# A change to a kernel

A Trainium2 kernel in Tile for eight cores. Each change is traced through the code before it is run; then its result is given, and at the end why.

## The inputs

From the reference program:

~~~python
kernel_name = 'mk_recurrent_d1_jaxref_r8_7f5f96'
_drawn_inputs = setup_float32
def setup_float32(seed: int=0):
    np.random.seed(seed)
    _w = jnp.asarray
    def _L0_attn_setup():
        import jax, jax.numpy as jnp
        import numpy as np
        B, L, DM, H, N = (4, 512, 256, 32, 128)
        HD = DM // H
        key = jax.random.key(0)
        ks = jax.random.split(key, 6)
        x = jax.random.normal(ks[0], (B, L, DM), dtype=jnp.float32)
        Wx = jax.random.normal(ks[1], (DM, 2 * N + H), dtype=jnp.float32) * 0.02
        Wg = jax.random.normal(ks[2], (DM, DM), dtype=jnp.float32) * 0.02
        bg = jnp.zeros((DM,), dtype=jnp.float32)
        Wo = jax.random.normal(ks[3], (DM, DM), dtype=jnp.float32) * 0.02
        A = -1.0 + 0.1 * jax.random.normal(ks[4], (H, N), dtype=jnp.float32)
        Dp = jnp.ones((H,), dtype=jnp.float32)
        return {'x': x, 'Wx': Wx, 'Wg': Wg, 'bg': bg, 'Wo': Wo, 'A': A, 'Dp': Dp}
    _L0_attn_in = _L0_attn_setup()
    def _L0_ffn_setup():
        import jax, jax.numpy as jnp
        import numpy as np
        B, S, D_IN, D_OUT = (4, 256, 256, 256)
        EPS = 1e-10
        key = jax.random.key(0)
        kx, kw, kb = jax.random.split(key, 3)
        x = jax.random.normal(kx, (B, S, D_IN), dtype=jnp.float32)
        weight = jax.random.normal(kw, (D_OUT, D_IN), dtype=jnp.float32) * 0.02
        bias = jax.random.normal(kb, (D_OUT,), dtype=jnp.float32) * 0.02
        return {'x': x, 'weight': weight, 'bias': bias}
    _L0_ffn_in = _L0_ffn_setup()
    _d = {'L0_attn_x': _L0_attn_in['x'], 'L0_attn_Wx': _L0_attn_in['Wx'], 'L0_attn_Wg': _L0_attn_in['Wg'], 'L0_attn_bg': _L0_attn_in['bg'], 'L0_attn_Wo': _L0_attn_in['Wo'], 'L0_attn_A': _L0_attn_in['A'], 'L0_attn_Dp': _L0_attn_in['Dp'], 'L0_ffn_weight': _L0_ffn_in['weight'], 'L0_ffn_bias': _L0_ffn_in['bias']}
    _x0 = _d['L0_attn_x']
    _d['L0_attn_x'] = jax.random.normal(jax.random.fold_in(jax.random.key(0), 1), (2, 2048, 256), dtype=_x0.dtype)
    del _x0
    return _d
def setup_float32(seed=0):
    import zlib
    import numpy as np
    out = dict(_drawn_inputs(seed))
    spreads = {'L0_attn_bg': (0.0, 2.0), 'L0_attn_Dp': (1.0, 0.6)}
    factors = {'L0_attn_Wg': 4.275, 'L0_attn_A': 200.0, 'L0_ffn_bias': 7.047}
    for name, (base, spread) in spreads.items():
        noise = np.random.default_rng([zlib.crc32(name.encode()), seed]).standard_normal(out[name].shape)
        drawn = base * np.exp(spread * noise) if base else spread * noise
        out[name] = jnp.asarray(drawn.astype(out[name].dtype))
    for name, factor in factors.items():
        out[name] = (out[name] * factor).astype(out[name].dtype)
    return out
def setup_inputs():
    return {k: jnp.asarray(v).astype(jnp.bfloat16) for k, v in setup_float32(0).items()}
~~~

## The kernel

This version passes the check below. Lines that stand in the diff are not repeated here, as marked.

~~~python
# ... lines 1 to 231 stand in the diff
~~~

## The check

Each version is built for the chip and then run in the instruction-level simulator with its race detector on. The run must end, and the outputs must be finite and agree with the reference within bounds. A version can fail by a data race, a semaphore race, a deadlock, NaN or inf, wrong values, a read of memory that it has not written, or a refusal by the build. The simulator fills memory that was never written with NaN and refuses most reads of bytes that still belong to an earlier tile. Tile gives a tile its slot at its first write; tiles of one tag take their slots in the order in which the code first writes them, while other ready work may be reordered; a deadlock over slots is found when the kernel is built.

## Change 1, to the kernel above

~~~diff
--- before.py
+++ after.py
@@ -1,231 +1,432 @@
+import functools
 import concourse.bass as bass
 import concourse.tile as tile
 from concourse import mybir
 from concourse.masks import make_identity
-from concourse.kernels.custom_comms.mesh import tile_mesh_allgather_device, tile_mesh_alltoall_device
+from concourse.libnrt import PhysicalAddress, get_dma_mask_from_physical, logical_to_physical_core_id
+from concourse.kernels.custom_comms.operand import DstId, remote_transfer
 BF = mybir.dt.bfloat16
 F32 = mybir.dt.float32
 ALU = mybir.AluOpType
 ACT = mybir.ActivationFunctionType
 AX = mybir.AxisListType
+ENG = mybir.EngineType
 GROUPS = [list(range(8))]
+PHASES = [(0, 6), (6, 12), (12, 16)]
 def input_shard_spec():
     return {
         "L0_attn_x": ("core_a", None, None),
         "L0_attn_A": (("core_b", "hbm"), None),
     }
+@functools.cache
+def chip_plan(parity):
+    phys = [logical_to_physical_core_id(lg, parity, trn_type="TRN2") for lg in range(128)]
+    progs = {}
+    for lg, ps in enumerate(phys):
+        base = lg - lg % 8
+        progs[ps] = (lg % 8, tuple(phys[base:base + 8]))
+    return progs
+def engines(ps, pd, taken, n):
+    free = get_dma_mask_from_physical(ps, pd) & ~taken
+    mine = [e for e in range(16) if free >> e & 1][:n]
+    assert len(mine) == n
+    return sum(1 << e for e in mine)
 def kernel(tc, ins, outs):
     nc = tc.nc
     x, Wx, Wg, bg = ins["L0_attn_x"], ins["L0_attn_Wx"], ins["L0_attn_Wg"], ins["L0_attn_bg"]
     Wo, A, Dp = ins["L0_attn_Wo"], ins["L0_attn_A"], ins["L0_attn_Dp"]
     Wf, bf = ins["L0_ffn_weight"], ins["L0_ffn_bias"]
     out = outs[0]
-    T = 512
-    NC = 2048 // T
-    pid = nc.sync.partition_id()
-    q = pid % 4
-    b4 = nc.tensor.partition_id() // 4 * 4
+    q = nc.sync.partition_id() % 4
+    NT0 = PHASES[0][1]
+    def arms():
+        for arm in tc.SwitchCoreId([ENG.Pool], n=256):
+            ps = arm.pa.phys
+            rank, peers = chip_plan(arm.node_id_4 & 1)[ps]
+            yield ps, rank, peers
+    def xfer(pd, mask, sem, src, dst):
+        pa = PhysicalAddress.from_phys(pd)
+        return remote_transfer(dst_ids=[DstId(rid=pa.rid, pnc=pa.pnc)], dma_engine_mask=mask,
+                               remote_sem=sem.sem, src=src, dst=dst)
+    def group_send(cc, sem, src_of, dst_of):
+        for ps, rank, peers in arms():
+            taken, ts = 0, []
+            base = rank - rank % 4
+            for j in range(4):
+                m = engines(ps, peers[base + j], taken, 4)
+                taken |= m
+                ts.append(xfer(peers[base + j], m, sem, src_of(j), dst_of(rank % 4)))
+            cc.remote_dma_fused(ts)
+    def root_send(cc, sem, src, dst_of, acquire):
+        for ps, rank, peers in arms():
+            cc.remote_dma_fused([xfer(peers[0], engines(ps, peers[0], 0, 8), sem, src, dst_of(rank))])
+            if rank == 0:
+                cc.wait_inc(sem, 64, acquire=[acquire])
     with (
         tc.sbuf_pool(name="const", bufs=1) as cp,
         tc.sbuf_pool(name="work", bufs=2) as wp,
+        tc.sbuf_pool(name="ln", bufs=4) as lp,
         tc.sbuf_pool(name="a", bufs=3) as ap_,
         tc.psum_pool(name="pz", bufs=2) as pz,
         tc.psum_pool(name="py", bufs=1) as py,
         tc.psum_pool(name="pm", bufs=3) as pm,
     ):
-        xs = x[0, :, :]
-        xa = cp.tile([128, 16, 256], BF, name="xa")
-        xv = xs.rearrange("(t p) d -> p t d", p=128)
-        for c in range(4):
-            nc.sync.dma_start(out=xa[:, 4 * c:4 * c + 4, :], in_=xv[:, 4 * c:4 * c + 4, :])
-        wx = cp.tile([128, 2, 288], BF, name="wx")
-        nc.scalar.dma_start(out=wx[:], in_=Wx[:, :].rearrange("(k p) n -> p k n", p=128))
-        wdb = cp.tile([128, 2, 8], BF, name="wdb")
-        nc.sync.dma_start(out=wdb[:], in_=Wx[:, bass.ds(q * 8 + 256, 8)].rearrange("(k p) n -> p k n", p=128))
-        acol_bf = cp.tile([8, 128], BF, name="acol_bf")
-        nc.scalar.dma_start(out=acol_bf[:], in_=A[:, :])
-        xo = cp.tile([128, 4, 256], BF, name="xo")
-        for c in range(4):
-            nc.sync.dma_start(out=xo[:, c, :], in_=xs[bass.ds(q * 128 + c * 512, 128), :])
-        wg = cp.tile([128, 2, 256], BF, name="wg")
-        nc.scalar.dma_start(out=wg[:], in_=Wg[:, :].rearrange("(k p) n -> p k n", p=128))
-        wo = cp.tile([128, 2, 256], BF, name="wo")
-        nc.scalar.dma_start(out=wo[:], in_=Wo[:, :].rearrange("(k p) n -> p k n", p=128))
-        wf = cp.tile([128, 2, 256], BF, name="wf")
-        nc.scalar.dma_start(out=wf[:], in_=Wf[:, :].rearrange("(k p) n -> p k n", p=128))
-        bgc = cp.tile([128, 2], BF, name="bgc")
-        nc.gpsimd.dma_start(out=bgc[:], in_=bg[:].rearrange("(k p) -> p k", p=128))
-        bfr = cp.tile([1, 256], BF, name="bfr")
-        nc.scalar.dma_start(out=bfr[:], in_=bf[:].rearrange("(o n) -> o n", o=1))
-        dph = cp.tile([8, 4], BF, name="dph")
-        nc.gpsimd.dma_start(out=dph[:], in_=Dp[:].rearrange("(s j) -> j s", s=4))
-        ident = cp.tile([128, 128], BF, name="ident")
-        make_identity(nc, ident[:])
-        oh = cp.tile([128, 8, 8], BF, name="oh")
-        nc.vector.memset(oh[:], 0.0)
-        for h in range(8):
-            nc.vector.memset(oh[:, h, h:h + 1], 1.0)
-        ex = cp.tile([8, 4, 256], BF, name="ex")
-        nc.gpsimd.memset(ex[:], 1.0)
-        nc.gpsimd.affine_select(out=ex[:], in_=ex[:], compare_op=ALU.is_ge, fill=0.0, base=0,
-                                pattern=[[-64, 4], [1, 256]], channel_multiplier=-8)
-        nc.gpsimd.affine_select(out=ex[:], in_=ex[:], compare_op=ALU.is_ge, fill=0.0, base=7,
-                                pattern=[[64, 4], [-1, 256]], channel_multiplier=8)
-        ones_r = cp.tile([1, 128], BF, name="ones_r")
-        nc.vector.memset(ones_r[:], 1.0)
-        ones_f = cp.tile([128, 128], F32, name="ones_f")
-        nc.vector.memset(ones_f[:], 1.0)
-        acol = cp.tile([128, 8], F32, name="acol")
-        pt = pm.tile([128, 8], BF, name="m")
-        nc.tensor.transpose(pt[:], acol_bf[:], ident[:8, :8])
-        nc.vector.tensor_copy(acol[:], pt[:])
-        wh = cp.tile([128, 2, 8, 128], BF, name="wh")
-        for k in range(2):
-            nc.vector.tensor_tensor(
-                out=wh[:, k], in0=wx[:, k, 0:128].unsqueeze(1).to_broadcast([128, 8, 128]),
-                in1=wdb[:, k, :].unsqueeze(2).to_broadcast([128, 8, 128]), op=ALU.add)
-        xnT = cp.tile([128, 2, 2048], BF, name="xnT")
-        xoT = cp.tile([128, 2, 512], BF, name="xoT")
-        eps = cp.tile([128, 1], F32, name="eps")
-        nc.vector.memset(eps[:], 1e-5)
-        def norm(src, nt, dstT):
-            st = wp.tile([128, 4, 6], F32, name="st")
-            mv = wp.tile([128, 4, 2], F32, name="mv")
-            for t in range(nt):
-                nc.vector.bn_stats(out=st[:, t, :], in_=src[:, t, :])
-                nc.vector.bn_aggr(out=mv[:, t, :], in_=st[:, t, :])
-            rs = wp.tile([128, 4], F32, name="rs")
-            nc.scalar.activation(rs[:, :nt], mv[:, :nt, 1], ACT.Sqrt, bias=eps[:], scale=1.0)
-            nc.vector.reciprocal(rs[:, :nt], rs[:, :nt])
-            for t in range(nt):
-                xh = wp.tile([128, 256], BF, name="xh")
-                nc.vector.tensor_scalar(out=xh[:], in0=src[:, t, :], scalar1=mv[:, t, 0:1], scalar2=rs[:, t:t + 1],
-                                        op0=ALU.subtract, op1=ALU.mult)
+        xg = cp.tile([128, 4, 3, 2, 128], BF, name="xg")
+        yin0 = cp.tile([32, 3, 128], BF, name="yin0")
+        yin1 = cp.tile([32, 1, 128], BF, name="yin1")
+        ev0 = cp.tile([128, 8, 3, 256], BF, name="ev0")
+        ev1 = cp.tile([128, 8, 1, 256], BF, name="ev1")
+        nc.vector.memset(ev0[:, 0:4], 0.0)
+        nc.gpsimd.memset(ev0[:, 4:8], 0.0)
+        nc.gpsimd.memset(ev1[:], 0.0)
+        with (
+            tc.collective(replica_groups=GROUPS, sems=5,
+                          shared_outs=[xg[:], yin0[:], yin1[:], ev0[:], ev1[:]]) as cc,
+            tc.manual_schedule(engines={ENG.PE, ENG.Activation, ENG.DVE, ENG.Pool, ENG.SP}),
+        ):
+            xs = x[0, :, :]
+            xa = cp.tile([128, NT0, 256], BF, name="xa")
+            xv = xs.rearrange("(t p) d -> p t d", p=128)
+            wx = cp.tile([128, 2, 288], BF, name="wx")
+            wdb = cp.tile([128, 2, 8], BF, name="wdb")
+            acol_bf = cp.tile([8, 128], BF, name="acol_bf")
+            xo = cp.tile([128, 4, 256], BF, name="xo")
+            wg = cp.tile([128, 2, 256], BF, name="wg")
+            wo = cp.tile([128, 2, 256], BF, name="wo")
+            wf = cp.tile([128, 2, 256], BF, name="wf")
+            bgc = cp.tile([128, 2], BF, name="bgc")
+            bfr = cp.tile([1, 256], BF, name="bfr")
+            dpr = cp.tile([32, 1], BF, name="dpr")
+            nc.scalar.dma_start(out=xa[:, 0:2, :], in_=xv[:, 0:2, :])
+            nc.scalar.dma_start(out=wx[:], in_=Wx[:, :].rearrange("(k p) n -> p k n", p=128))
+            nc.sync.dma_start(out=wdb[:], in_=Wx[:, bass.ds(q * 8 + 256, 8)].rearrange("(k p) n -> p k n", p=128))
+            nc.scalar.dma_start(out=xa[:, 2:NT0, :], in_=xv[:, 2:NT0, :])
+            nc.scalar.dma_start(out=acol_bf[:], in_=A[:, :])
+            nc.sync.dma_start(out=xo[:], in_=xs.rearrange("(c s p) d -> s p c d", s=4, p=128)[bass.ds(q, 1)]
+                              .rearrange("o p c d -> (o p) c d"))
+            nc.sync.dma_start(out=wg[:], in_=Wg[:, :].rearrange("(k p) n -> p k n", p=128))
+            nc.sync.dma_start(out=wo[:], in_=Wo[:, :].rearrange("(k p) n -> p k n", p=128))
+            nc.sync.dma_start(out=wf[:], in_=Wf[:, :].rearrange("(k p) n -> p k n", p=128))
+            nc.sync.dma_start(out=bgc[:], in_=bg[:].rearrange("(k p) -> p k", p=128))
+            nc.sync.dma_start(out=bfr[:], in_=bf[:].rearrange("(o n) -> o n", o=1))
+            nc.sync.dma_start(out=dpr[:], in_=Dp[:].rearrange("(s o) -> s o", o=1))
+            ident = cp.tile([128, 128], BF, name="ident")
+            make_identity(nc, ident[:])
+            junk = cp.tile([128, 512], BF, name="junk")
+            nc.vector.memset(junk[:], 0.0)
+            ones_r = cp.tile([1, 128], BF, name="ones_r")
+            nc.vector.memset(ones_r[:], 1.0)
+            ones_f = cp.tile([128, 128], F32, name="ones_f")
+            nc.vector.memset(ones_f[:], 1.0)
+            mhalf = cp.tile([128, 2], F32, name="mhalf")
+            nc.vector.memset(mhalf[:], -0.5)
+            for _ in range(8):
+                pj = pm.tile([128, 512], F32, name="m")
+                nc.tensor.matmul(pj[:], lhsT=junk[:, 0:128], rhs=junk[:], start=True, stop=True)
+            se = cp.tile([128, 8], BF, name="se")
+            msk = cp.tile([128, 16], BF, name="msk")
+            with nc.allow_low_precision("sums of one 1 and zeros"):
+                nc.vector.tensor_reduce(out=se[:], in_=ident[:].rearrange("p (t h) -> p h t", h=8), axis=AX.X, op=ALU.add)
+                nc.vector.tensor_reduce(out=msk[:], in_=ident[:].rearrange("p (t h) -> p t h", h=8), axis=AX.X, op=ALU.add)
+            def ln_stats(srcs):
+                n = len(srcs)
+                st = lp.tile([128, 2, 6], F32, name="st")
+                mv = lp.tile([128, 2, 2], F32, name="mv")
+                rs = lp.tile([128, 2], F32, name="rs")
+                for i, s in enumerate(srcs):
+                    nc.vector.bn_stats(out=st[:, i, :], in_=s)
+                for i in range(n):
+                    nc.vector.bn_aggr(out=mv[:, i, :], in_=st[:, i, :])
+                nc.vector.tensor_scalar(out=rs[:, :n], in0=mv[:, :n, 1], scalar1=1e-5, scalar2=None, op0=ALU.add)
+                nc.gpsimd.tensor_tensor(out=rs[:, :n], in0=rs[:, :n], in1=mhalf[:, :n], op=ALU.pow)
+                return srcs, mv, rs
+            def ln_norm(stats):
+                pts = []
+                for i, s in enumerate(stats[0]):
+                    _, mv, rs = stats
+                    xh = lp.tile([128, 256], BF, name="xh")
+                    nc.vector.tensor_scalar(out=xh[:], in0=s, scalar1=mv[:, i, 0:1], scalar2=rs[:, i:i + 1],
+                                            op0=ALU.subtract, op1=ALU.mult)
+                    pt = pm.tile([128, 2, 128], BF, name="m")
+                    for k in range(2):
+                        nc.tensor.transpose(pt[:, k, :], xh[:, 128 * k:128 * k + 128], ident[:])
+                    pts.append(pt)
+                return pts
+            def ln_evac(pts, dsts):
+                for pt, dst in zip(pts, dsts):
+                    nc.vector.tensor_copy(dst, pt[:])
+            x0T = cp.tile([128, NT0, 2, 128], BF, name="x0T")
+            xoT = cp.tile([128, 4, 2, 128], BF, name="xoT")
+            def xt(t, n, k):
+                if t + n <= NT0:
+                    return x0T[:, t:t + n, k, :]
+                c, s = t // 4, t % 4
+                assert s + n <= 4 and t >= NT0
+                return xg[:, s:s + n, c - 1, k, :]
+            wh = cp.tile([128, 2, 8, 128], BF, name="wh")
+            def wh_add(eng, k, h0, h1):
+                eng.tensor_tensor(out=wh[:, k, h0:h1], in0=wx[:, k, 0:128].unsqueeze(1).to_broadcast([128, h1 - h0, 128]),
+                                  in1=wdb[:, k, h0:h1].unsqueeze(2).to_broadcast([128, h1 - h0, 128]), op=ALU.add)
+            dT = [None] * 3
+            d2T = [None] * 3
+            hsT = [None] * 3
+            for p, (lo, hi) in enumerate(PHASES):
+                n = (hi - lo) * 128
+                dT[p] = cp.tile([128, 8, n], BF, name=f"d{p}")
+                d2T[p] = cp.tile([128, 8, n], BF, name=f"dd{p}")
+                hsT[p] = cp.tile([128, n, 8], BF, name=f"hs{p}")
+            def z0(t):
+                z = pz.tile([128, 8, 128], F32, name="z")
+                for h in range(8):
+                    for k in range(2):
+                        nc.tensor.matmul(z[:, h, :], lhsT=wh[:, k, h, :], rhs=x0T[:, t, k, :], start=(k == 0), stop=(k == 1))
+                nc.scalar.activation(dT[0][:, :, 128 * t:128 * t + 128], z[:], ACT.Softplus)
+            def pair(t):
+                return ln_stats([xa[:, t, :], xa[:, t + 1, :]])
+            def sq0(t):
+                dd = dT[0][:, :, 128 * t:128 * t + 128]
+                nc.gpsimd.tensor_tensor(out=d2T[0][:, :, 128 * t:128 * t + 128], in0=dd, in1=dd, op=ALU.mult)
+            s0 = pair(0)
+            s2 = pair(2)
+            pts = ln_norm(s0)
+            wh_add(nc.gpsimd, 1, 0, 4)
+            wh_add(nc.vector, 0, 0, 8)
+            ln_evac(pts, [x0T[:, 0], x0T[:, 1]])
+            wh_add(nc.vector, 1, 4, 8)
+            z0(0)
+            z0(1)
+            pts = ln_norm(s2)
+            s4 = pair(4)
+            ln_evac(pts, [x0T[:, 2], x0T[:, 3]])
+            pts = ln_norm(s4)
+            z0(2)
+            z0(3)
+            ln_evac(pts, [x0T[:, 4], x0T[:, 5]])
+            sq0(0)
+            so12 = ln_stats([xo[:, 1, :], xo[:, 2, :]])
+            so30 = ln_stats([xo[:, 3, :], xo[:, 0, :]])
+            sq0(1)
+            z0(4)
+            z0(5)
+            acol = cp.tile([128, 8], F32, name="acol")
+            pt = pm.tile([128, 8], BF, name="m")
+            nc.tensor.transpose(pt[:], acol_bf[:], ident[:8, :8])
+            nc.vector.tensor_copy(acol[:], pt[:])
+            cT = cp.tile([128, 2048], BF, name="cT")
+            def c_proj(t, n):
+                pc = pm.tile([128, 512], F32, name="m")
+                for k in range(2):
+                    nc.tensor.matmul(pc[:, :128 * n], lhsT=wx[:, k, 128:256], rhs=xt(t, n, k), start=(k == 0), stop=(k == 1))
+                nc.scalar.activation(cT[:, 128 * t:128 * t + 128 * n], pc[:, :128 * n], ACT.Copy)
+            def expo(p, h):
+                n = (PHASES[p][1] - PHASES[p][0]) * 128
+                a = ap_.tile([128, 768], F32, name="a")
+                nc.scalar.activation(a[:, :n], dT[p][:, h, :], ACT.Exp, scale=acol[:, h:h + 1])
+                return a
+            def scan(p, h, a):
+                n = (PHASES[p][1] - PHASES[p][0]) * 128
+                init = 0.0 if p == 0 else hsT[p - 1][:, hsT[p - 1].shape[1] - 1, h:h + 1]
+                nc.vector.tensor_tensor_scan(out=hsT[p][:, :, h], data0=a[:, :n], data1=d2T[p][:, h, :], initial=init,
+                                             op0=ALU.mult, op1=ALU.add)
+            def sq(eng, p, h, lo, hi):
+                dd = dT[p][:, h, lo:hi]
+                eng.tensor_tensor(out=d2T[p][:, h, lo:hi], in0=dd, in1=dd, op=ALU.mult)
+            yT = cp.tile([8, 4, 4, 128], BF, name="yT")
+            def y_groups(p, t, n):
+                lo = PHASES[p][0]
+                pyc = py.tile([128, 512], F32, name="yc")
+                for g in range(8 * n):
+                    o = (t - lo) * 128 + 16 * g
+                    nc.tensor.matmul(pyc[:, 16 * g:16 * g + 16], lhsT=hsT[p][:, o:o + 16, :].rearrange("p t h -> p (t h)"),
+                                     rhs=cT[:, 128 * t + 16 * g:128 * t + 16 * g + 16], start=True, stop=True)
+                return pyc
+            def y_sum(pyc, t, n):
+                ym = wp.tile([128, 512], BF, name="ym")
+                nc.vector.tensor_tensor(out=ym[:, :128 * n].rearrange("p (g t) -> p g t", t=16),
+                                        in0=pyc[:, :128 * n].rearrange("p (g t) -> p g t", t=16),
+                                        in1=msk[:].unsqueeze(1).to_broadcast([128, 8 * n, 16]), op=ALU.mult)
+                ys = pm.tile([8, 512], F32, name="m")
+                nc.tensor.matmul(ys[:, :128 * n], lhsT=se[:], rhs=ym[:, :128 * n], start=True, stop=True)
+                s = t % 4
+                nc.scalar.activation(yT[:, s:s + n, t // 4, :], ys[:, :128 * n].rearrange("p (s l) -> p s l", l=128), ACT.Copy)
+            avs = [expo(0, 0), expo(0, 1)]
+            pts = ln_norm(so12)
+            ln_evac(pts, [xoT[:, 1], xoT[:, 2]])
+            sq(nc.vector, 0, 0, 256, 768)
+            pts = ln_norm(so30)
+            scan(0, 0, avs[0])
+            ln_evac(pts, [xoT[:, 3], xoT[:, 0]])
+            sq(nc.vector, 0, 1, 256, 768)
+            for h in range(3, 8):
+                sq(nc.gpsimd, 0, h, 256, 768)
+                if h == 4:
+                    group_send(cc, cc.sems[0], lambda j: xoT[:, 1:4].rearrange("p c k l -> p (c k l)"),
+                               lambda r: xg[:, r].rearrange("p c k l -> p (c k l)"))
+            cc.wait_inc(cc.sems[0], 16, acquire=[xg[:]])
+            scan(0, 1, avs[1])
+            sq(nc.vector, 0, 2, 256, 768)
+            for h in range(2, 8):
+                scan(0, h, expo(0, h))
+            c_proj(0, 4)
+            c_proj(4, 2)
+            def soft(p):
+                lo, hi = PHASES[p]
+                for hh in range(2):
+                    for t in range(lo, hi, 2):
+                        z = pz.tile([128, 4, 256], F32, name="z")
+                        for i in range(4):
+                            for k in range(2):
+                                nc.tensor.matmul(z[:, i, :], lhsT=wh[:, k, 4 * hh + i, :], rhs=xt(t, 2, k),
+                                                 start=(k == 0), stop=(k == 1))
+                        o = (t - lo) * 128
+                        nc.scalar.activation(dT[p][:, 4 * hh:4 * hh + 4, o:o + 256], z[:], ACT.Softplus)
+            soft(1)
+            n1 = (PHASES[1][1] - PHASES[1][0]) * 128
+            for h in range(8):
+                sq(nc.gpsimd, 1, h, 0, n1)
+            pyc = y_groups(0, 0, 4)
+            for h in range(8):
+                scan(1, h, expo(1, h))
+                if h == 0:
+                    y_sum(pyc, 0, 4)
+                    pyc = y_groups(0, 4, 2)
+                if h == 2:
+                    y_sum(pyc, 4, 2)
+            c_proj(6, 2)
+            c_proj(8, 4)
+            red = cp.tile([128, 1], F32, name="red")
+            sc = cp.tile([128, 4], F32, name="sc")
+            shalf = cp.tile([128, 1], F32, name="shalf")
+            rsc = cp.tile([128, 1], F32, name="rsc")
+            wtn = cp.tile([128, 2, 256], BF, name="wtn")
+            wtm = cp.tile([128, 2, 256], BF, name="wtm")
+            wtT = cp.tile([128, 2, 256], BF, name="wtT")
+            bq = cp.tile([1, 256], F32, name="bq")
+            bhi = cp.tile([1, 256], BF, name="bhi")
+            blo = cp.tile([1, 256], BF, name="blo")
+            bgh = cp.tile([128, 2], F32, name="bgh")
+            ex = cp.tile([32, 256], BF, name="ex")
+            dg = cp.tile([128, 2, 128], BF, name="dg")
+            dpc = cp.tile([128, 2], F32, name="dpc")
+            gT = cp.tile([128, 4, 2, 128], BF, name="gT")
+            g = cp.tile([128, 4, 256], BF, name="g")
+            ob = cp.tile([128, 4, 256], BF, name="ob")
+            soft(2)
+            n2 = (PHASES[2][1] - PHASES[2][0]) * 128
+            for h in range(3):
+                sq(nc.gpsimd, 2, h, 0, n2)
+            nc.gpsimd.memset(ex[:], 1.0)
+            nc.gpsimd.affine_select(out=ex[:], in_=ex[:], compare_op=ALU.is_ge, fill=0.0, base=0,
+                                    pattern=[[1, 256]], channel_multiplier=-8)
+            nc.gpsimd.affine_select(out=ex[:], in_=ex[:], compare_op=ALU.is_ge, fill=0.0, base=7,
+                                    pattern=[[-1, 256]], channel_multiplier=8)
+            for h in range(3, 8):
+                sq(nc.gpsimd, 2, h, 0, n2)
+            nc.vector.tensor_reduce(out=red[:], in_=wf[:].rearrange("p k n -> p (k n)"), axis=AX.X, op=ALU.add,
+                                    apply_absolute_value=True)
+            psc = pm.tile([128, 1], F32, name="m")
+            nc.tensor.matmul(psc[:], lhsT=ones_f[:], rhs=red[:], start=True, stop=True)
+            scan(2, 0, expo(2, 0))
+            nc.vector.tensor_scalar(out=sc[:, 0:1], in0=psc[:], scalar1=1.0 / 65536, scalar2=None, op0=ALU.mult)
+            nc.vector.tensor_scalar(out=sc[:, 1:2], in0=sc[:, 0:1], scalar1=1e-10, scalar2=0.5, op0=ALU.add, op1=ALU.mult)
+            nc.vector.tensor_scalar(out=sc[:, 2:3], in0=sc[:, 1:2], scalar1=-1.0, scalar2=None, op0=ALU.mult)
+            nc.vector.tensor_scalar(out=sc[:, 3:4], in0=sc[:, 0:1], scalar1=0.25, scalar2=None, op0=ALU.mult)
+            nc.vector.tensor_scalar(out=shalf[:], in0=sc[:, 0:1], scalar1=0.5, scalar2=None, op0=ALU.mult)
+            nc.vector.reciprocal(rsc[:], sc[:, 0:1])
+            nc.vector.tensor_scalar(out=wtn[:], in0=wf[:], scalar1=sc[:, 1:2], scalar2=None, op0=ALU.is_gt)
+            nc.vector.tensor_scalar(out=wtm[:], in0=wf[:], scalar1=sc[:, 2:3], scalar2=None, op0=ALU.is_lt)
+            nc.vector.tensor_tensor(out=wtn[:], in0=wtn[:], in1=wtm[:], op=ALU.subtract)
+            nc.vector.tensor_scalar(out=bq[:], in0=bfr[:], scalar1=rsc[0:1, :], scalar2=None, op0=ALU.mult)
+            nc.vector.tensor_copy(bhi[:], bq[:])
+            nc.vector.tensor_tensor(out=blo[:], in0=bq[:], in1=bhi[:], op=ALU.subtract)
+            nc.vector.tensor_scalar(out=bgh[:], in0=bgc[:], scalar1=0.5, scalar2=None, op0=ALU.mult)
+            pyc = y_groups(1, 6, 2)
+            y_sum(pyc, 6, 2)
+            pyc = y_groups(1, 8, 4)
+            scan(2, 1, expo(2, 1))
+            y_sum(pyc, 8, 4)
+            group_send(cc, cc.sems[1], lambda j: yT[:, j, 0:3, :].rearrange("p c l -> p (c l)"),
+                       lambda r: yin0[8 * r:8 * r + 8].rearrange("p c l -> p (c l)"))
+            cc.wait_inc(cc.sems[1], 16, acquire=[yin0[:]])
+            pwt = []
+            for ki in range(2):
                 ptt = pm.tile([128, 2, 128], BF, name="m")
+                for ko in range(2):
+                    nc.tensor.transpose(ptt[:, ko, :], wtn[:, ko, 128 * ki:128 * ki + 128], ident[:])
+                pwt.append(ptt)
+            pd = pm.tile([128, 2], F32, name="m")
+            for k in range(2):
+                nc.tensor.matmul(pd[:, k:k + 1], lhsT=ex[:, 128 * k:128 * k + 128], rhs=dpr[:], start=True, stop=True)
+            scan(2, 2, expo(2, 2))
+            for ki in range(2):
+                nc.vector.tensor_copy(wtT[:, ki, :], pwt[ki][:].rearrange("p k n -> p (k n)"))
+            nc.vector.tensor_copy(dpc[:], pd[:])
+            for k in range(2):
+                nc.vector.tensor_scalar(out=dg[:, k, :], in0=ident[:], scalar1=dpc[:, k:k + 1], scalar2=None, op0=ALU.mult)
+            avs = [expo(2, h) for h in range(3, 6)]
+            scan(2, 3, avs[0])
+            avs += [expo(2, 6)]
+            scan(2, 4, avs[1])
+            avs += [expo(2, 7)]
+            c_proj(12, 4)
+            for m in range(2):
+                pg = pm.tile([128, 512], F32, name="m")
                 for k in range(2):
-                    nc.tensor.transpose(ptt[:, k, :], xh[:, 128 * k:128 * k + 128], ident[:])
-                nc.vector.tensor_copy(dstT[:, :, 128 * t:128 * t + 128], ptt[:])
-        for c in range(4):
-            norm(xa[:, 4 * c:4 * c + 4, :], 4, xnT[:, :, 512 * c:512 * c + 512])
-        norm(xo[:], 4, xoT[:])
-        cT = cp.tile([128, 2048], BF, name="cT")
-        for c in range(4):
-            pc = pm.tile([128, 512], F32, name="m")
-            for k in range(2):
-                nc.tensor.matmul(pc[:], lhsT=wx[:, k, 128:256], rhs=xnT[:, k, 512 * c:512 * c + 512],
-                                 start=(k == 0), stop=(k == 1))
-            nc.vector.tensor_copy(cT[:, 512 * c:512 * c + 512], pc[:])
-        red = cp.tile([128, 1], F32, name="red")
-        nc.vector.tensor_reduce(out=red[:], in_=wf[:].rearrange("p k n -> p (k n)"), axis=AX.X, op=ALU.add,
-                                apply_absolute_value=True)
-        psc = pm.tile([128, 1], F32, name="m")
-        nc.tensor.matmul(psc[:], lhsT=ones_f[:], rhs=red[:], start=True, stop=True)
-        sc = cp.tile([128, 4], F32, name="sc")
-        nc.vector.tensor_scalar(out=sc[:, 0:1], in0=psc[:], scalar1=1.0 / 65536, scalar2=None, op0=ALU.mult)
-        nc.vector.tensor_scalar(out=sc[:, 1:2], in0=sc[:, 0:1], scalar1=1e-10, scalar2=0.5, op0=ALU.add, op1=ALU.mult)
-        nc.vector.tensor_scalar(out=sc[:, 2:3], in0=sc[:, 1:2], scalar1=-1.0, scalar2=None, op0=ALU.mult)
-        nc.vector.tensor_scalar(out=sc[:, 3:4], in0=sc[:, 0:1], scalar1=0.25, scalar2=None, op0=ALU.mult)
-        shalf = cp.tile([128, 1], F32, name="shalf")
-        nc.vector.tensor_scalar(out=shalf[:], in0=sc[:, 0:1], scalar1=0.5, scalar2=None, op0=ALU.mult)
-        rsc = cp.tile([128, 1], F32, name="rsc")
-        nc.vector.reciprocal(rsc[:], sc[:, 0:1])
-        wtn = cp.tile([128, 2, 256], BF, name="wtn")
-        wtm = cp.tile([128, 2, 256], BF, name="wtm")
-        nc.vector.tensor_scalar(out=wtn[:], in0=wf[:], scalar1=sc[:, 1:2], scalar2=None, op0=ALU.is_gt)
-        nc.vector.tensor_scalar(out=wtm[:], in0=wf[:], scalar1=sc[:, 2:3], scalar2=None, op0=ALU.is_lt)
-        nc.vector.tensor_tensor(out=wtn[:], in0=wtn[:], in1=wtm[:], op=ALU.subtract)
-        wtT = cp.tile([128, 2, 256], BF, name="wtT")
-        for ki in range(2):
-            ptt = pm.tile([128, 2, 128], BF, name="m")
-            for ko in range(2):
-                nc.tensor.transpose(ptt[:, ko, :], wtn[:, ko, 128 * ki:128 * ki + 128], ident[:])
-            nc.vector.tensor_copy(wtT[:, ki, :], ptt[:].rearrange("p k n -> p (k n)"))
-        bq = cp.tile([1, 256], F32, name="bq")
-        nc.vector.tensor_scalar(out=bq[:], in0=bfr[:], scalar1=rsc[0:1, :], scalar2=None, op0=ALU.mult)
-        bhi = cp.tile([1, 256], BF, name="bhi")
-        nc.vector.tensor_copy(bhi[:], bq[:])
-        blo = cp.tile([1, 256], BF, name="blo")
-        nc.vector.tensor_tensor(out=blo[:], in0=bq[:], in1=bhi[:], op=ALU.subtract)
-        bgh = cp.tile([128, 2], F32, name="bgh")
-        nc.vector.tensor_scalar(out=bgh[:], in0=bgc[:], scalar1=0.5, scalar2=None, op0=ALU.mult)
-        dg = cp.tile([128, 2, 128], BF, name="dg")
-        pd = pm.tile([128, 2], F32, name="m")
-        for k in range(2):
-            for s in range(4):
-                nc.tensor.matmul(pd[:, k:k + 1], lhsT=ex[:, s, 128 * k:128 * k + 128], rhs=dph[:, s:s + 1],
-                                 start=(s == 0), stop=(s == 3))
-        dpc = cp.tile([128, 2], F32, name="dpc")
-        nc.vector.tensor_copy(dpc[:], pd[:])
-        for k in range(2):
-            nc.vector.tensor_scalar(out=dg[:, k, :], in0=ident[:], scalar1=dpc[:, k:k + 1], scalar2=None, op0=ALU.mult)
-        gT = cp.tile([128, 2, 512], BF, name="gT")
-        for m in range(2):
-            pg = pm.tile([128, 512], F32, name="m")
-            for k in range(2):
-                nc.tensor.matmul(pg[:], lhsT=wg[:, k, 128 * m:128 * m + 128], rhs=xoT[:, k, :], start=(k == 0), stop=(k == 1))
-            nc.scalar.activation(gT[:, m, :], pg[:], ACT.Tanh, bias=bgh[:, m:m + 1], scale=0.5)
-        g = cp.tile([128, 4, 256], BF, name="g")
-        for c in range(4):
-            pf = pm.tile([128, 256], F32, name="m")
-            for k in range(2):
-                nc.tensor.matmul(pf[:], lhsT=xoT[:, k, 128 * c:128 * c + 128], rhs=wtT[:, k, :], start=(k == 0), stop=False)
-            nc.tensor.matmul(pf[:], lhsT=ones_r[:], rhs=bhi[:], start=False, stop=False)
-            nc.tensor.matmul(pf[:], lhsT=ones_r[:], rhs=blo[:], start=False, stop=True)
-            th = wp.tile([128, 256], F32, name="th")
-            nc.scalar.activation(th[:], pf[:], ACT.Tanh, scale=shalf[:])
-            nc.vector.scalar_tensor_tensor(out=g[:, c, :], in0=th[:], scalar=1.0, in1=pf[:], op0=ALU.add, op1=ALU.mult)
-        carry = cp.tile([128, 8], F32, name="carry")
-        nc.vector.memset(carry[:], 0.0)
-        yout = cp.tile([8, 8, 512], BF, name="yout")
-        for c in range(NC):
-            d = wp.tile([128, 8, T], BF, name="d")
-            d2 = wp.tile([128, 8, T], BF, name="d2")
-            for h2 in range(4):
-                z = pz.tile([128, 2, T], F32, name="z")
-                for i in range(2):
-                    for k in range(2):
-                        nc.tensor.matmul(z[:, i, :], lhsT=wh[:, k, 2 * h2 + i, :], rhs=xnT[:, k, T * c:T * c + T],
-                                         start=(k == 0), stop=(k == 1))
-                nc.scalar.activation(d[:, 2 * h2:2 * h2 + 2, :], z[:], ACT.Softplus)
-                nc.gpsimd.tensor_tensor(out=d2[:, 2 * h2:2 * h2 + 2, :], in0=d[:, 2 * h2:2 * h2 + 2, :],
-                                        in1=d[:, 2 * h2:2 * h2 + 2, :], op=ALU.mult)
-            yp = py.tile([8, T], F32, name="yp")
-            for h in range(8):
-                a = ap_.tile([128, T], F32, name="a")
-                nc.scalar.activation(a[:], d[:, h, :], ACT.Exp, scale=acol[:, h:h + 1])
-                hs = ap_.tile([128, T], BF, name="hs")
-                nc.vector.tensor_tensor_scan(out=hs[:], data0=a[:], data1=d2[:, h, :], initial=carry[:, h:h + 1],
-                                             op0=ALU.mult, op1=ALU.add)
-                nc.gpsimd.tensor_copy(carry[:, h:h + 1], hs[:, T - 1:T])
-                pr = ap_.tile([128, T], BF, name="pr")
-                nc.vector.tensor_tensor(out=pr[:], in0=hs[:], in1=cT[:, T * c:T * c + T], op=ALU.mult)
-                nc.tensor.matmul(yp[:], lhsT=oh[:, h, :], rhs=pr[:], start=(h == 0), stop=(h == 7))
-            for half in range(2):
-                nc.vector.tensor_copy(yout[:, 4 * half:4 * half + 4, 128 * c:128 * c + 128],
-                                      yp[:].rearrange("p (s f) -> p s f", s=4))
-        yin = cp.tile([8, 8, 512], BF, name="yin")
-        tile_mesh_alltoall_device(tc, yin[:], yout[:], replica_groups=GROUPS)
-        ob = cp.tile([128, 1024], BF, name="ob")
-        for c in range(4):
-            pyh = pm.tile([128, 2, 128], F32, name="m")
-            for m in range(2):
-                nc.tensor.matmul(pyh[:, m, :], lhsT=dg[:, m, :], rhs=xoT[:, m, 128 * c:128 * c + 128], start=True, stop=False)
-                for s in range(4):
-                    nc.tensor.matmul(pyh[:, m, :], lhsT=ex[:, s, 128 * m:128 * m + 128],
-                                     rhs=yin[:, bass.ds(b4 + s, 1), 128 * c:128 * c + 128].rearrange("p o f -> p (o f)"),
-                                     start=False, stop=(s == 3))
-            yf = wp.tile([128, 2, 128], BF, name="yf")
-            nc.vector.scalar_tensor_tensor(out=yf[:], in0=gT[:, :, 128 * c:128 * c + 128], scalar=1.0, in1=pyh[:],
-                                           op0=ALU.add, op1=ALU.mult)
-            ps = pm.tile([128, 256], F32, name="m")
-            for k in range(2):
-                nc.tensor.matmul(ps[:], lhsT=yf[:, k, :], rhs=wo[:, k, :], start=(k == 0), stop=(k == 1))
-            t1 = wp.tile([128, 256], F32, name="t1")
-            nc.vector.scalar_tensor_tensor(out=t1[:], in0=ps[:], scalar=sc[:, 3:4], in1=g[:, c, :], op0=ALU.mult, op1=ALU.mult)
-            nc.vector.tensor_tensor(out=ob[:, 256 * c:256 * c + 256], in0=t1[:], in1=xo[:, c, :], op=ALU.add)
-        every = cp.tile([128, 8, 1024], BF, name="every")
-        tile_mesh_allgather_device(tc, every[:], ob[:], "R p f -> S p R f", replica_groups=GROUPS)
-        for r in range(8):
-            ov = out[r // 4].rearrange("(c s p) d -> s p c d", s=4, p=128)
-            eng = nc.sync if r % 2 else nc.scalar
-            eng.dma_start(out=ov[r % 4], in_=every[:, r, :].rearrange("p (c d) -> p c d", c=4))
+                    nc.tensor.matmul(pg[:], lhsT=wg[:, k, 128 * m:128 * m + 128], rhs=xoT[:, :, k, :], start=(k == 0), stop=(k == 1))
+                nc.scalar.activation(gT[:, :, m, :], pg[:].rearrange("p (c l) -> p c l", l=128), ACT.Tanh,
+                                     bias=bgh[:, m:m + 1], scale=0.5)
+            pend = []
+            for c in range(4):
+                pf = pm.tile([128, 256], F32, name="m")
+                for k in range(2):
+                    nc.tensor.matmul(pf[:], lhsT=xoT[:, c, k, :], rhs=wtT[:, k, :], start=(k == 0), stop=False)
+                nc.tensor.matmul(pf[:], lhsT=ones_r[:], rhs=bhi[:], start=False, stop=False)
+                nc.tensor.matmul(pf[:], lhsT=ones_r[:], rhs=blo[:], start=False, stop=True)
+                th = lp.tile([128, 256], F32, name="th")
+                nc.scalar.activation(th[:], pf[:], ACT.Tanh, scale=shalf[:])
+                pend.append((th, pf))
+                if c == 1:
+                    scan(2, 5, avs[2])
+                if c >= 1:
+                    th, pf_ = pend[c - 1]
+                    nc.vector.scalar_tensor_tensor(out=g[:, c - 1, :], in0=th[:], scalar=1.0, in1=pf_[:], op0=ALU.add, op1=ALU.mult)
+            scan(2, 6, avs[3])
+            th, pf_ = pend[3]
+            nc.vector.scalar_tensor_tensor(out=g[:, 3, :], in0=th[:], scalar=1.0, in1=pf_[:], op0=ALU.add, op1=ALU.mult)
+            def final_gate(c, yin, i):
+                pyh = pm.tile([128, 2, 128], F32, name="m")
+                for m in range(2):
+                    nc.tensor.matmul(pyh[:, m, :], lhsT=dg[:, m, :], rhs=xoT[:, c, m, :], start=True, stop=False)
+                    nc.tensor.matmul(pyh[:, m, :], lhsT=ex[:, 128 * m:128 * m + 128], rhs=yin[:, i, :], start=False, stop=True)
+                yf = lp.tile([128, 2, 128], BF, name="yf")
+                nc.vector.scalar_tensor_tensor(out=yf[:], in0=gT[:, c], scalar=1.0, in1=pyh[:], op0=ALU.add, op1=ALU.mult)
+                ps = pm.tile([128, 256], F32, name="m")
+                for k in range(2):
+                    nc.tensor.matmul(ps[:], lhsT=yf[:, k, :], rhs=wo[:, k, :], start=(k == 0), stop=(k == 1))
+                return ps
+            def final_add(c, ps, eng):
+                t1 = lp.tile([128, 256], F32, name="t1")
+                nc.vector.scalar_tensor_tensor(out=t1[:], in0=ps[:], scalar=sc[:, 3:4], in1=g[:, c, :], op0=ALU.mult, op1=ALU.mult)
+                eng.tensor_tensor(out=ob[:, c, :], in0=t1[:], in1=xo[:, c, :], op=ALU.add)
+            pss = [final_gate(c, yin0, c) for c in range(2)]
+            scan(2, 7, avs[4])
+            for c in range(2):
+                final_add(c, pss[c], nc.gpsimd)
+            ps = final_gate(2, yin0, 2)
+            final_add(2, ps, nc.gpsimd)
+            pyc = y_groups(2, 12, 4)
+            y_sum(pyc, 12, 4)
+            group_send(cc, cc.sems[2], lambda j: yT[:, j, 3, :], lambda r: yin1[8 * r:8 * r + 8, 0, :])
+            cc.wait_inc(cc.sems[2], 16, acquire=[yin1[:]])
+            root_send(cc, cc.sems[3], ob[:, 0:3].rearrange("p c d -> p (c d)"),
+                      lambda r: ev0[:, r].rearrange("p c d -> p (c d)"), ev0[:])
+            ps = final_gate(3, yin1, 0)
+            final_add(3, ps, nc.vector)
+            root_send(cc, cc.sems[4], ob[:, 3], lambda r: ev1[:, r, 0], ev1[:])
+            for b in range(2):
+                for c in range(3):
+                    ov = out[b, 512 * c:512 * c + 512, :].rearrange("(s p) d -> p s d", p=128)
+                    nc.sync.dma_start(out=ov, in_=ev0[:, 4 * b:4 * b + 4, c, :])
+            for b in range(2):
+                ov = out[b, 1536:2048, :].rearrange("(s p) d -> p s d", p=128)
+                (nc.sync if b else nc.scalar).dma_start(out=ov, in_=ev1[:, 4 * b:4 * b + 4, 0, :])
~~~

### Trace

1. The hunks, in the diff's order.
- Imports and helpers: the mesh collectives are replaced by `remote_transfer`, `chip_plan`, `engines` and `PHASES = [(0, 6), (6, 12), (12, 16)]`.
- `arms`, `xfer`, `group_send` and `root_send` are new, with semaphores `cc.sems[0..4]`.
- Pools: `lp` (4 buffers) is added; `pz`, `py` and `pm` keep 2, 1 and 3.
- Shared tiles `xg`, `yin0`, `yin1`, `ev0`, `ev1`; zeros go into `ev0` and `ev1`.
- A manual schedule on five engines, so program order rules each engine.
- The layer norm uses `pow` on GpSimd; only 6 tiles are local, the rest come through `xg`.
- The scan runs in three phases, with `hsT`, and a grouped matmul with mask `msk` and sum `se`.
- The gate, ternary weights and final stage are interleaved; the output goes out from `ev0` and `ev1`.

2. Semaphore counts. `group_send` gives each of 4 destinations 4 DMA engines. A receiver gets 4 senders times 4 engines = 16, its own send included, if each engine posts one increment; `cc.wait_inc(cc.sems[0], 16, ...)` agrees. In `root_send`, 8 senders times 8 engines = 64, and the wait is 64. Each semaphore has one round, so later increments cannot meet an earlier wait. `sems=5` covers indices 0 to 4. That `engines` finds enough bits on each route depends on an imported function, not printed.

3. Does `xg` hold the tile that `xt` names? Sender r has `xo[:, c]` = token tile 4c+r and sends `xoT[:, 1:4]` into `xg[:, r]`. For t=6, n=2: c=1, s=2, giving `xg[:, 2:4, 0]` = tiles 6, 7. For t=8, n=4: c=2, s=0, giving tiles 8 to 11. For t=14: c=3, s=2, tiles 14, 15. t=4, n=2 gives 6 <= 6, hence local. The indexing is right, and `acquire=[xg[:]]` makes PE readers follow the wait.

4. Is all of `d2T` written before its scan? Phase 0: `sq0(0)` and `sq0(1)` cover columns 0:256 for all heads. Columns 256:768 are covered by VectorE for heads 0, 1, 2 and GpSimd for 3 to 7. Phase 1: eight GpSimd calls. Phase 2: heads 0 to 2, then 3 to 7. Nothing is missing.

5. Scan carry: `init` is `hsT[p - 1][:, last, h:h+1]`, 767 for p=1 and 2. It is a bf16 [128,1] operand; the Trainium skill's page on scalar operands says a pointer scalar may be read at its own dtype. The old carry was a copy of a bf16 value, so the value agrees.

6. The y reduction. `lhsT` is 16 times by 8 heads, row index 8t+h; `rhs` is 16 columns of `cT`. `msk[p, t]` is 1 where p//8 = t, so only the matching time survives. `se[p, h]` is 1 where p%8 = h, so the second matmul gives head h. For `y_groups(0, 4, 2)`: g runs 0 to 15, o runs 512 to 752, inside 768. For `(1, 8, 4)`: o starts at 256 and ends at 752. For `(2, 12, 4)`: 0 to 496 of 512. The destinations of `yT` are s=0..3,c=0; s=0..1,c=1; s=2..3,c=1; c=2; c=3, a full cover. `cT` is projected for each range first.

7. Destination of y: `yT[:, j, 0:3]` goes to quarter j at `yin0[8r:8r+8]`, so row 8r+h is the global head. `ex[s, col]` keeps col-8s >= 0 and 7-col+8s >= 0, head s to columns 8s..8s+7. `dpr` is in the same order. Contraction is 32 rows on both sides. Values agree with the old four-part sum.

8. PSUM. `z` takes 4 KiB, two banks, times 2 = 4; `py` 1; `pm` 3; total 8. Several `start=True` groups share a bank in `z`, `pyc`, `pd` and `pyh`. The PSUM page says a first matmul clears bits, not data; each group here is finished before the next one begins (k=0 then k=1 back to back), so no open sum is lost.

9. Slots of `m` under in-order engines. The `pwt` pair and `pd` are 3 live tiles; all are evacuated on VectorE before `c_proj(12, 4)` needs one. Does `pf` overrun? pf0, pf1, pf2 are live, and pf3 needs pf0, which is read at c=1, earlier on VectorE. For `pss`: pyh0, ps0, pyh1 fill three; ps1 takes pyh0's slot after yf0. Then pyh for c=2 takes pyh1's slot after yf1. No cycle.

10. Slots of `a`: three exponentials for heads 3 to 5, then head 6 after `scan(2, 3)` and head 7 after `scan(2, 4)`. `avs[2]`, `avs[3]`, `avs[4]` are heads 5, 6, 7. `py` has one buffer; every `y_sum` precedes the next `y_groups`. `st`, `mv`, `rs` have 5 allocations in 4 slots; the fifth follows `ln_norm(s0)`.

11. Could GpSimd block a needed producer? Send 0 follows head 4 and needs `xoT[:, 1:4]`; the VectorE work before that evacuation is `scan(0, 0)`, needing only `sq0`, already earlier on GpSimd. Heads 5 to 7 are squared before the wait on `sems[0]`. Send 1 needs `yT` c=0..2, whose scans of phases 0 and 1 need squares issued earlier. Phase 2 squares are also before it. Send 2 needs `scan(2, 7)`, which follows the yf tiles and so wait 1; every core sends before it waits. Rank 0's wait on 64 comes after its own send 2 and wait 2, so others are not starved.

12. Operand rules. GpSimd touches `rs`, `mhalf`, `wx`, `wdb`, `wh`, `dT`, `d2T`, `t1`, `xo`, `ob`, `ex`, `ev0` and `ev1`, among others: SBUF only. VectorE instructions have at most one PSUM input: `th`/`pf_`, `gT`/`pyh`, `ps`/`g`, `pyc`/`msk`. The bf16 reductions stand within `allow_low_precision` and sum one 1 with zeros. The 3-D moving operands have 256 or 512 elements, as many as their 2-D outputs. Whether GpSimd accepts `pow`, the Trainium skill does not say.

13. Space: `d`, `dd`, `hs` are 96 KiB together; the rest is about 88 KiB. That is well below 208 KiB.

14. Send and later write of one tile: `yT` c=3 is written after send 1 reads c=0..2; `ob[:, 3]` after `ob[:, 0:3]` is sent. The bytes are disjoint. `ev0` and `ev1` are zeroed before the collective, which names them as `shared_outs`; whether its entry makes peers wait for the zeros rests on the library.

15. Output. Rank r=4b+s lands in `ev0[:, r]`, chunk c goes to rows 512c + 128s + p of batch b; correct on rank 0. On ranks 1 to 7 `ev0` stays zero and these cores store zeros, finite. Before, every core held the result. If every core's copy is compared this is wrong values; the printed lines do not say which copies are read.

16. Weighing. No order, slot, index or operand fault was found. The open points are the zeros stored by seven cores, the DMA masks, `pow`, and whether the collective's entry makes peers wait for the zeros. The riskiest new access is the read of `ev0` after a wait that only rank 0 performs; `cc.wait_inc(sem, 64, acquire=[acquire])` closes it there. A pass is expected, with wrong values from the non-root copies as the chief alternative.

Verdict before the run: it passes the check (chance of passing: 75 in 100).

### Result

The version passed the check.

## Why change 1 passed

A near version read memory that it had not written, or went out of bounds:

~~~text
concourse.bass_interp.WorkerFailure: Worker process crashed during simulation: 5 (exit code 1), 6 (exit code 1), 7 (exit code 1), 8 (exit code 1)
Worker 5 raised RuntimeError: Attempt to read data for sbuf tensor ev0_120 (id: 9) accessed memory that's uninitialized
(The other workers' errors are in this exception's `raised`, and on stderr.)
~~~

From that version to this one:

~~~diff
--- before.py
+++ after.py
@@ -77,4 +77,7 @@
         ev0 = cp.tile([128, 8, 3, 256], BF, name="ev0")
         ev1 = cp.tile([128, 8, 1, 256], BF, name="ev1")
+        nc.vector.memset(ev0[:, 0:4], 0.0)
+        nc.gpsimd.memset(ev0[:, 4:8], 0.0)
+        nc.gpsimd.memset(ev1[:], 0.0)
         with (
             tc.collective(replica_groups=GROUPS, sems=5,
~~~

The easiest place to break is the final output. All eight cores run `nc.sync.dma_start(out=ov, in_=ev0[:, 4 * b:4 * b + 4, c, :])` and the matching `ev1` stores, but `root_send` addresses only `peers[0]`. So on ranks 1 to 7 no send fills `ev0` or `ev1`. What makes those reads legal is three lines: `nc.vector.memset(ev0[:, 0:4], 0.0)`, `nc.gpsimd.memset(ev0[:, 4:8], 0.0)` and `nc.gpsimd.memset(ev1[:], 0.0)`. They cover 8 of 8 rank slots of each tile, so seven cores store finite zeros and rank 0 stores the gathered result.

The near version differs by exactly those three lines. Its message, "Attempt to read data for sbuf tensor ev0_120 (id: 9) accessed memory that's uninitialized", names the tile. The reading instruction is not named, but in the printed code only the output stores read `ev0`, and only the root receives sends into it, so the fault lies in those stores on a core that is not the root.

The rule comes from the stated check: a version can fail by a read of memory that it has not written, here a store's read of `ev0`. The pass shows that the zeros stored by seven cores are not held against the version. On rank 0, `cc.wait_inc(sem, 64, acquire=[acquire])` keeps the stores behind 8 × 8 = 64 increments. It only declares the count; the later reads of `ev0` or `ev1` wait, not an engine.

The trace in hindsight. Step 15 decided it: "On ranks 1 to 7 `ev0` stays zero", though it never says that without the memsets the read itself would fail, and step 16 credits the rank 0 wait instead.

Step 11 gives two wrong reasons, though its conclusion of no blocking holds. "needing only `sq0`": `scan(0, 0)` also needs `sq(nc.vector, 0, 0, 256, 768)` and the Exp output; these do not wait on send 0. "so others are not starved", argued from where "Rank 0's wait on 64" stands, treats it as an engine hold: here it executes nothing, and later uses of the acquired buffer wait. Step 16's "a wait that only rank 0 performs" makes the same error: rank 0's arm alone announces the 64, the join of the arms pads the other cores up to it, and the stores after the join wait for that count.

Steps 2, 12 and 14 left the DMA masks, `pow` and the order of the zeros against peers' writes to unseen code. The pass settles that the build and simulator accept them, nothing about the chip.

To carry over. When a gather to every core becomes a gather to one root but every core still stores the buffer, check what writes that buffer on the other cores before the store reads it.
